# A change to a kernel

A Trainium2 kernel in raw Bass for eight cores. Each change is traced through the code before it is run; then its result is given, and at the end why.

## The inputs

From the reference program:

~~~python
kernel_name = 'mk_seq_preln_d1_jaxref_r4_5c32e5'
_drawn_inputs = setup_inputs
def setup_inputs(seed: int=0):
    np.random.seed(seed)
    _w = jnp.asarray
    def _L0_attn_setup():
        import jax, jax.numpy as jnp
        import numpy as np
        B, T, D, C = (4, 2048, 256, 64)
        key = jax.random.key(seed)
        k1, k2, k3 = jax.random.split(key, 3)
        out = jax.random.normal(k1, (B, T, D), jnp.float32)
        W_write = jax.random.normal(k2, (D, D), jnp.float32) / np.float32(np.sqrt(D))
        W_read = jax.random.normal(k3, (D, D), jnp.float32) / np.float32(np.sqrt(D))
        decay = jnp.float32(4.6)
        log_alpha = jnp.log(jnp.float32(0.03))
        return {'out': out, 'W_write': W_write, 'W_read': W_read, 'decay': decay, 'log_alpha': log_alpha}
    _L0_attn_in = _L0_attn_setup()
    def _L0_ffn_setup():
        import jax, jax.numpy as jnp
        import numpy as np
        HID = 256
        INTER = 1024
        RDIM = 128
        HEADS = 4
        NUM_EXPERTS = 4096
        NUM_KEYS = 128
        TOPK = 8
        B, T = (2, 512)
        key = jax.random.key(seed)
        ks = jax.random.split(key, 8)
        s = lambda fan_in: 1.0 / np.sqrt(fan_in)
        return {'hidden_states': jax.random.normal(ks[0], (B, T, HID), jnp.float32), 'Wq': jax.random.normal(ks[1], (HEADS * RDIM, HID), jnp.float32) * s(HID), 'keys': jax.random.normal(ks[2], (HEADS, NUM_KEYS, 2, RDIM // 2), jnp.float32) * s(RDIM // 2), 'down_embed': jax.random.normal(ks[3], (NUM_EXPERTS, HID), jnp.float32) * 0.02, 'up_embed': jax.random.normal(ks[4], (NUM_EXPERTS, HID), jnp.float32) * 0.02, 'Wg': jax.random.normal(ks[5], (INTER, HID), jnp.float32) * s(HID), 'Wu': jax.random.normal(ks[6], (INTER, HID), jnp.float32) * s(HID), 'Wd': jax.random.normal(ks[7], (HID, INTER), jnp.float32) * s(INTER)}
    _L0_ffn_in = _L0_ffn_setup()
    _d = {'L0_attn_out': _L0_attn_in['out'], 'L0_attn_W_write': _L0_attn_in['W_write'], 'L0_attn_W_read': _L0_attn_in['W_read'], 'L0_attn_decay': _L0_attn_in['decay'], 'L0_attn_log_alpha': _L0_attn_in['log_alpha'], 'L0_ffn_Wq': _L0_ffn_in['Wq'], 'L0_ffn_keys': _L0_ffn_in['keys'], 'L0_ffn_down_embed': _L0_ffn_in['down_embed'], 'L0_ffn_up_embed': _L0_ffn_in['up_embed'], 'L0_ffn_Wg': _L0_ffn_in['Wg'], 'L0_ffn_Wu': _L0_ffn_in['Wu'], 'L0_ffn_Wd': _L0_ffn_in['Wd']}
    _x0 = _d['L0_attn_out']
    _d['L0_attn_out'] = jax.random.normal(jax.random.fold_in(jax.random.key(seed), 1), (8, 512, 256), dtype=_x0.dtype)
    del _x0
    return _d
def setup_inputs(seed=0):
    import zlib
    import numpy as np
    out = dict(_drawn_inputs(seed))
    spreads = {}
    factors = {'L0_ffn_Wq': 8.0, 'L0_ffn_keys': 8.0, 'L0_ffn_down_embed': 8.0, 'L0_ffn_up_embed': 8.0}
    for name, (base, spread) in spreads.items():
        noise = np.random.default_rng([zlib.crc32(name.encode()), seed]).standard_normal(out[name].shape)
        drawn = base * np.exp(spread * noise) if base else spread * noise
        out[name] = jnp.asarray(drawn.astype(out[name].dtype))
    for name, factor in factors.items():
        out[name] = (out[name] * factor).astype(out[name].dtype)
    return out
~~~

## The kernel

This version passes the check below. Parts that the changes do not touch are left out, as marked.

~~~python
from contextlib import ExitStack
import concourse.bass as bass
from concourse import mybir
ALU = mybir.AluOpType
ACT = mybir.ActivationFunctionType
F32, F16, BF16, I32, U32 = mybir.dt.float32, mybir.dt.float16, mybir.dt.bfloat16, mybir.dt.int32, mybir.dt.uint32
AX_X = mybir.AxisListType.X
NCORES = 8
P = 128
T, D = 512, 256
NQ = T // P
KC = D // P
INTER = 1024
NIC = INTER // P
HEADS, NK, TOPK, HALF = 4, 128, 8, 64
PICKS = HEADS * TOPK
NE = 4096
NI = NE // P
EPS = 1e-5
X_SCALE = 2.0 ** 10
W_SCALE = 2.0 ** 14
P_SCALE = 2.0 ** 12
HALVES = ((0, 0), (0, 1), (1, 0))
EXPONENT = 0x7F800000
PIECE = 1024
NPIECE = 2 * KC * NE // PIECE
NDOWN = NPIECE // 2
BLOCKS = NI // NDOWN
NCHUNK = 4
CHUNK = P // NCHUNK
BUILD = CHUNK // 2
QUARTER = CHUNK // 4
LANES = 4
A_LANES = 2
PER_GROUP = 2 * BUILD * NI
ROW_WORDS = NQ * PER_GROUP // 2
NQUARTER = P // QUARTER
def dense_kernel(nc, x, wwrite, wreadT, scalars, wq, keys, down, up, wg, wu, wd,
                 ident_d, diffs_d, causal_d, iota_d, rank_d, out):
    ctx = ExitStack()
    with ctx:
        def sbuf(name, cols, dt=F32):
            return ctx.enter_context(nc.sbuf_tensor(name, [P, cols], dt))
        sems = {}
        def sem(name):
            if name not in sems:
                sems[name] = ctx.enter_context(nc.semaphore(name))
            return sems[name]
        class Region:
            def __init__(self, whole, start=0):
                self.whole, self.at = whole, start
            def take(self, n, dt=F32):
                words = n if dt in (F32, I32, U32) else n // 2
                v = self.whole[:, self.at:self.at + words]
                self.at += words
                assert self.at <= self.whole.shape[1], self.at
                return v if dt == F32 else v.bitcast(dt)
        embs = sbuf("embs", NPIECE * PIECE)
        raw_emb = embs[:, :]
        parts = embs[:, :].bitcast(F16).rearrange("p (m s c) -> p m s c", m=NPIECE, s=2)
        def down_w(s, k, i):
            at = k * BLOCKS * P + (i % BLOCKS) * P
            return parts[:, i // BLOCKS, s, at:at + P]
        def up_piece(s, m):
            if s == 1:
                return parts[:, NDOWN + m, 0]
            if m < 2:
                return homes[:, m]
            return parts[:, NDOWN + m - 2, 1]
        def up_w(s, i):
            at = (i % BLOCKS) * D
            return up_piece(s, i // BLOCKS)[:, at:at + D]
        a = Region(embs, NDOWN * PIECE)
        xin = a.take(NQ * D).rearrange("p (q d) -> p q d", q=NQ)
# ... lines 75 to 87 left out
        BLOCKS_RAW, BLOCKS_MLP = s.at // T, 20
        e = Region(zone, s.at)
        wq_sb = e.take(4 * D).rearrange("p (g d) -> p g d", g=4)
        keys_sb = e.take(4 * NK).rearrange("p (g k) -> p g k", g=4)
# ... lines 92 to 107 left out
        def a_rows(n, part, g):
            whole = a_sb[:, n].rearrange("p u (s b i r) -> p u s b i r", s=2, b=BUILD // A_LANES, r=A_LANES)
            return whole[:, :, part, g // A_LANES, :, g % A_LANES]
        def b_rows(n, g):
            return b_sb[:, n].rearrange("p (b j r) -> p b j r", b=BUILD // LANES, r=LANES)[:, g // LANES, :, g % LANES]
        late = sbuf("late", 5 * KC * INTER // 2)
        wgu_s = late[:, 0:4 * KC * INTER // 2].bitcast(F16).rearrange("p (s g k n) -> p s g k n", s=2, g=2, k=KC)
        s = Region(late)
        hit, hit_key = (s.take(2 * NQ * PICKS * 8, F16).rearrange("p (m k r) -> p m k r", k=8, r=8) for _ in range(2))
        s = Region(late)
        g32 = s.take(2 * QUARTER * P)
        xperm = s.take(NCHUNK * D).rearrange("p (c d) -> p c d", c=NCHUNK)
        P_LATE = s.at
        p_late = [s.take(NI // 2 * QUARTER * NQ).rearrange("p (i t) -> p i t", i=NI // 2) for _ in range(4)]
        NSCALED = 3
        scaled_sb = sbuf("scaled", NSCALED * PIECE)
        scaled = scaled_sb[:, :].rearrange("p (n c) -> p n c", c=PIECE)
        homes = scaled[:, 2].bitcast(F16).rearrange("p (n c) -> p n c", n=2)
        squared = [scaled[:, n].bitcast(BF16) for n in (0, 1, 0, 1, 2, 2, 2)]
        squared += [late[:, P_LATE + n * PIECE:P_LATE + (n + 1) * PIECE].bitcast(BF16) for n in (0, 1, 0)]
        small = sbuf("small", 6104)
        s = Region(small)
        x2s = s.take(2 * KC * T, F16).rearrange("p (s k t) -> p s k t", s=2, k=KC)
        x1 = s.take(NQ * D).rearrange("p (q d) -> p q d", q=NQ)
        p_late += [x1[:, 2 * n:2 * n + 2].rearrange("p q d -> p (q d)").rearrange("p (i t) -> p i t", i=NI // 2) for n in range(2)]
        hit_p = small[:, s.at:s.at + PER_GROUP].bitcast(F16).rearrange("p (n s b i r) -> p n s b i r", n=2, s=2, b=BUILD // A_LANES, r=A_LANES)
        top = s.take(2 * NQ * HEADS * TOPK).rearrange("p (g q h k) -> p g q h k", g=2, q=NQ, h=HEADS)
        topi = s.take(2 * NQ * HEADS * TOPK, U32).rearrange("p (g q h k) -> p g q h k", g=2, q=NQ, h=HEADS)
        comb = s.take(HEADS * 64).rearrange("p (h a b) -> p h a b", h=HEADS, a=TOPK)
        best = s.take(NQ * PICKS).rearrange("p (q h k) -> p q h k", q=NQ, h=HEADS)
        besti = s.take(NQ * PICKS, U32)
        rank_of = s.take(2 * NQ * PICKS, U32).rearrange("p (n c) -> p n c", n=2)
        pick = rank_of.bitcast(F32)
        topf = s.take(2 * NQ * HEADS * TOPK, F16).rearrange("p (m r) -> p m r", r=8)
        past = s.take(NQ * PICKS)
        esub = s.take(NQ * PICKS)
        esum = s.take(NQ * HEADS)
        table = s.take(3 * NQ * PICKS).rearrange("p (n c) -> p n c", n=3)
        tab16 = s.take(4 * P, F16).rearrange("p (n t) -> p n t", n=4)
        hit_i = s.take(BUILD * NI, F16).rearrange("p (b i r) -> p b i r", b=BUILD // A_LANES, r=A_LANES)
        stats = s.take(NQ * 6).rearrange("p (q n) -> p q n", q=NQ)
        mv = s.take(NQ * 2).rearrange("p (q n) -> p q n", q=NQ)
        half_var, std, r0, r1, step, shift = (s.take(NQ) for _ in range(6))
        ident = s.take(P)
        rank = s.take(TOPK)
        scal = s.take(96)
        warm = s.take(P + 512, F16)
        ones = s.take(P)
        iota = warm[:, 0:P * LANES].rearrange("p (j r) -> p j r", r=LANES)
        psum = ctx.enter_context(nc.psum_tensor("psum", [P, 8 * 512], F32))
        def bank(n, count=1):
            return psum[:, 512 * n:512 * (n + count)]
        PAIR = (0, 4, 6, 2)
        SCORE_BANK = (4, 5, 0, 1)
        FOLD_BANK = (6, 7, 0, 1)
        WARM_UP = 25
        LATE_BUILDS = 5
        UP_BANK = (2, 3)
        DOWN_BANK = (6, 3)
        TABLE_BANK = 5
        KEY_SUM_BANK, W_SUM_BANK, TABLE_SUM_BANK = 6, 2, (5, 3)
        Z_BANKS = 3
        def z_bank(i):
            return bank((0, 1, 4 if i < 2 * BLOCKS else 2)[i % Z_BANKS])
        def col(n, k=1):
            return scal[:, n:n + k]
        KF, WG, WU, WD_, DN0, DN, UP, WQ, KEY = range(9)
        mx, mxr, pw, rp, ws = (10 * n for n in range(5))
        SIM_OUT, GATE_IN, H_SCALE, MLP_OUT, Z_IN0, Z_IN, PROB, EXP_OUT = range(50, 58)
        DEC, LA, NEG, POS, NAB, EXPN, LNN, LOGG, ALPHA, EPSILON = range(60, 70)
        SQUARES = 72
        UNUSED = 80
        def weight_parts(m):
            return (kf_s[:, m].rearrange("p k n -> p (k n)"), wgu_s[:, m, 0].rearrange("p k n -> p (k n)"),
                    wgu_s[:, m, 1].rearrange("p k n -> p (k n)"), wd_s[:, m].rearrange("p c d -> p (c d)"))
        LOOK = NDOWN * PIECE // 4
        DOWN_AFTER, TABLES_AFTER = (7, 19), 10
        DOWN_SUM_AFTER, UP_SUM_AFTER = 2, 17
        UP_PIECE_AFTER = (19, 20, 21, 24, 27, 29, 30, 31)
        SCATTER_AFTER = (15, 15, 18, 19, 20, 22, 26, 28)
        SCATTERS_AFTER_UP = (0, 0, 0, 2)
        EXP_AFTER = 6
        H_AFTER = (1, 2)
        DOWN_PIECE_AFTER = (3, 5, 8, 12, 16, 19)
        UP_SQUARES_AFTER = (10, 14)
        KEEP_AFTER = (16, 17, 19, 19, 21, 23)
        EARLY = 6
        ITEMS = [(n // 4, n % 4, range(0, NI // 2)) for n in range(EARLY)]
        ITEMS += [(0, n, range(NI // 2 + h * NI // 4, NI // 2 + (h + 1) * NI // 4)) for h in range(2) for n in range(4)]
        ITEMS += [(1, n, range(0, NI)) for n in (2, 3)] + [(1, n, range(NI // 2, NI)) for n in (0, 1)]
        THIRD, LAST_CUT, WHOLE, ALL_WHOLE = EARLY, EARLY + 4, EARLY + 8, len(ITEMS)
        ITEMS += [(c, e, range(0, NI)) for c in range(2, NCHUNK) for e in range(4)]
        BUILD_AFTER = (ALL_WHOLE - 1, ALL_WHOLE + 1, ALL_WHOLE + 3)
        def g_part(part, k):
            c, e, blocks = ITEMS[k]
            return g_s[:, c % 2, part, blocks[0]:blocks[-1] + 1, e * QUARTER * NQ:(e + 1) * QUARTER * NQ]
        def g_full(k):
            n = len(ITEMS[k][2]) * QUARTER * NQ
            if n < PIECE:
                at = k % 4 * PIECE // 2
                return g32[:, at:at + n].rearrange("p (i t) -> p i t", t=QUARTER * NQ)
            place = k - WHOLE + 2 if k < ALL_WHOLE else (k - ALL_WHOLE) % 4
            whole = g32[:, place * PIECE:(place + 1) * PIECE] if place < 2 else scaled[:, place - 2]
            return whole.rearrange("p (i t) -> p i t", t=QUARTER * NQ)
        def before(k):
            return k - 1 if k == ALL_WHOLE else k - 4
        def g_low_done(engine, k):
            engine.wait_ge(sem("g_lo"), k + 1)
        def g_ready(engine, c, first):
            k = {0: 3, NI // 2: THIRD + 3, 3 * NI // 4: LAST_CUT + 3}[first] if c == 0 else ALL_WHOLE + 4 * c - 5
            engine.wait_ge(sem("g_hi"), k + 1)
            g_low_done(engine, k)
        def g_low(engine, k):
            return engine.tensor_tensor(g_part(1, k), g_full(k), g_part(0, k), ALU.subtract)
        block = ctx.enter_context(nc.Block())
        @block.sync
        def _(sp):
            sp.dma_start(xin[:, 0:2].rearrange("p q d -> p (q d)"), x[:, 0:2 * D]).then_inc(sem("x_in0"), 16)
            sp.dma_start(col(DEC, 2), scalars).then_inc(sem("scal_in"), 16)
            sp.dma_start(ident, ident_d).then_inc(sem("ident_in"), 16)
            for dst, src in ((ww_sb, wwrite), (wr_sb, wreadT)):
                sp.dma_start(dst.rearrange("p k d -> p (k d)"), src).then_inc(sem("mat_in"), 16)
            sp.dma_start(diffs, diffs_d).then_inc(sem("diffs_in"), 16)
            sp.dma_start(wq_sb.rearrange("p g d -> p (g d)"), wq).then_inc(sem("wq_in"), 16)
            sp.dma_start(keys_sb.rearrange("p g k -> p (g k)"), keys).then_inc(sem("key_in"), 16)
            sp.dma_start(causal, causal_d).then_inc(sem("causal_in"), 16)
            sp.dma_start(raw_gu[:, 0:KC * INTER], wg).then_inc(sem("gate_in"), 16)
            sp.dma_start(raw_gu[:, KC * INTER:], wu).then_inc(sem("up_in"), 16)
            sp.dma_start(raw_wd, wd).then_inc(sem("wd_in"), 16)
            for n in range(4):
                sp.dma_start(raw_emb[:, n * LOOK:(n + 1) * LOOK], down[:, n * LOOK:(n + 1) * LOOK]).then_inc(sem(f"dn_in{n}"), 16)
            sp.wait_ge(sem("warmed"), 1)
            for dst, src in ((iota.rearrange("p j r -> p (j r)"), iota_d), (rank, rank_d)):
                sp.dma_start(dst, src).then_inc(sem("const_in"), 16)
            sp.wait_ge(sem("x2_lo"), 2 * KC)
            for n in range(4):
                at = NDOWN * PIECE + n * LOOK
                sp.dma_start(raw_emb[:, at:at + LOOK], up[:, n * LOOK:(n + 1) * LOOK]).then_inc(sem(f"upw_in{n}"), 16)
            sp.wait_ge(sem("gu_full"), NIC)
            for c in range(NCHUNK):
                for q in range(NQ):
                    sp.dma_start(xperm[q:P:NQ, c], x1[c * CHUNK:(c + 1) * CHUNK, q]).then_inc(sem("perm_in"), 16)
            for n in range(NQUARTER // 2):
                sp.wait_ge(sem("rows_built"), n + 1)
                if n < 2:
                    sp.wait_ge(sem("a_zero"), n + 1)
                else:
                    sp.wait_ge(sem("p_full"), 2 * (n - 2) + 2)
                rows = hit_p[:, n % 2].rearrange("p s b i r -> p (s b i r)")
                for u in range(NQ):
                    sp.dma_start(a_sb[u * PICKS:(u + 1) * PICKS, n % 2, u], rows[u * PICKS:(u + 1) * PICKS]).then_inc(sem(f"a_in{n % 2}"), 16)
            for c in range(NCHUNK):
                sp.wait_ge(sem("fin"), c + 1)
                sp.dma_start(out[c * P:(c + 1) * P], xperm[:, c]).then_inc(sem("stored"), 16)
            sp.wait_ge(sem("stored"), 16 * NCHUNK)
        @block.tensor
        def _(pe):
            def three(dst, stat, mov, ks=KC):
                n = 0
                for k in range(ks):
                    for s, m in HALVES:
                        last = pe.matmul(dst, stat(s, k), mov(m, k), start=(n == 0), stop=(n == 3 * ks - 1))
                        n += 1
                return last
# ... lines 272 to 275 left out
            def fold_attention(ec):
                pe.wait_ge(sem("mat_in"), 32)
                for k in range(KC):
                    last = pe.matmul(bank(2)[:, ec * D:(ec + 1) * D], ww_sb[:, k, ec * P:(ec + 1) * P], wr_sb[:, k, :],
                                     start=(k == 0), stop=(k == KC - 1))
                last.then_inc(sem("wc_full"), 1)
            def fold_keys(dc):
                for g in range(4):
                    for n in range(2):
                        own = slice(n * HALF, (n + 1) * HALF)
                        last = pe.matmul(bank(FOLD_BANK[2 * dc + n])[:, g * NK:(g + 1) * NK],
                                         wq_sb[own, g, dc * P:(dc + 1) * P], keys_sb[own, g, :], start=True, stop=True)
                        if g == 3:
                            last.then_inc(sem("kf_full"), 1)
            def transposed(dst, src, half, done):
                for q in (2 * half, 2 * half + 1):
                    for kc in range(KC):
                        at = (2 * kc + q % 2) * P
                        last = pe.transpose(dst[:, at:at + P], src[:, q, kc * P:(kc + 1) * P], ident)
                last.then_inc(sem(done), 1)
            pe.wait_ge(sem("ident_in"), 16)
# ... lines 297 to 309 left out
            def summed(dst, src, done):
                pe.matmul(dst, ones, src, start=True, stop=True).then_inc(sem(done), 1)
# ... lines 312 to 330 left out
            def second_transpose(half):
                pe.wait_ge(sem("x2n_first"), half + 1)
                if half == 0:
                    pe.wait_ge(sem("x2n_second"), 1)
                transposed(bank(2 + half), x2n, half, "t2_full")
# ... lines 336 to 400 left out
            def tables():
                pe.wait_ge(sem("indices"), 1)
                pe.wait_ge(sem("probs"), 1)
                for m in range(3):
                    last = pe.transpose(bank(TABLE_BANK)[:, m * P:(m + 1) * P], table[:, m, :], ident)
                last.then_inc(sem("tab_full"), 1)
            def scatter(n):
# ... lines 408 to 413 left out
                else:
                    pe.wait_ge(sem("p_used"), n - 1)
                    if n - 2 < EARLY:
                        pe.wait_ge(sem("p_late"), n - 1)
                for t in range(QUARTER):
# ... lines 419 to 437 left out
            for i in range(NI):
                z(i)
                if i == DOWN_SUM_AFTER:
                    pe.wait_ge(sem("squared"), 1)
                    pe.wait_ge(sem("mlp_free"), 6)
                    summed(bank(TABLE_SUM_BANK[0])[:, 0:1], col(mx + DN), "e_summed")
                if i == UP_SUM_AFTER:
                    pe.wait_ge(sem("upw_squared"), 1)
                    pe.wait_ge(sem("dn_scales"), 2)
                    summed(bank(TABLE_SUM_BANK[1])[:, 0:1], col(mx + UP), "e_summed")
                if i == TABLES_AFTER:
                    tables()
                for n, at in enumerate(SCATTER_AFTER):
                    if i == at:
                        scatter(n)
                if i in DOWN_AFTER:
                    mlp_down(DOWN_AFTER.index(i))
            pe.wait_ge(sem("z_out"), NI - 1)
            scattered = len(SCATTER_AFTER)
            for n in range(NQUARTER):
                c, e = n // 4, n % 4
                up_proj(c, range(e * NI // 4, (e + 1) * NI // 4))
                for _ in range(SCATTERS_AFTER_UP[n] if n < len(SCATTERS_AFTER_UP) else 1):
                    if scattered < NQUARTER:
                        scatter(scattered)
                        scattered += 1
        @block.scalar
        def _(act):
            def copy(dst, src, scale=1.0):
                return act.activation(dst, src, ACT.Copy, scale=scale)
            def load_table(func, n):
                act.activation(col(UNUSED + n), col(EPSILON), func).then_inc(sem("table_loaded"), 1)
            def root_of_variance(norm, n):
                tiles = slice(0, NQ) if norm == "ln1" else slice(2 * n, 2 * n + 2)
                act.wait_ge(sem(norm + "_var"), n + 1)
                act.activation(std[:, tiles], mv[:, tiles, 1], ACT.Sqrt, bias=col(EPSILON)).then_inc(sem(norm + "_std"), 1)
            def normalised(norm, n, dst, src, tiles, done):
                act.wait_ge(sem(norm + "_scale"), n + 1)
                for q in tiles:
                    last = act.activation(dst[:, q], src[:, q], ACT.Identity, bias=shift[:, q:q + 1], scale=r1[:, q:q + 1])
                last.then_inc(sem(done), 1)
# ... lines 479 to 492 left out
            def squares(n, src, into):
                if n >= 2:
                    act.wait_ge(sem("squares"), n)
                act.activation(squared[n][:, 0:src.shape[1]], src, ACT.Square, accum_out=into).then_inc(sem("squares"), 1)
# ... lines 497 to 508 left out
            def kf_hi(n):
                act.wait_ge(sem("kf_full"), n + 1)
                copy(kf_s[:, 0, n // 2, n % 2 * 512:(n % 2 + 1) * 512], bank(FOLD_BANK[n]), col(ws + KF)).then_inc(sem("kf_hi"), 1)
            def x2_hi(half):
                act.wait_ge(sem("t2_full"), half + 1)
                copy(x2s[:, 0].rearrange("p k (t q) -> p k q t", q=NQ)[:, :, 2 * half:2 * half + 2],
                     bank(2 + half).rearrange("p (k q t) -> p k q t", k=KC, q=2), X_SCALE).then_inc(sem("x2_hi"), 1)
            def table_squares(n):
                act.wait_ge(sem(f"dn_in{n}" if n < 4 else f"upw_in{n - 4}"), 16)
                squares(3 + n, raw_emb[:, n * LOOK:(n + 1) * LOOK], col(SQUARES + n) if n else col(mx + DN0))
# ... lines 519 to 531 left out
            def sim_out(q):
                for n in range(2):
                    act.wait_ge(sem("sim_full"), 2 * q + n + 1)
                    copy(sim[:, q, 4 * n:4 * n + 4].rearrange("p g k -> p (g k)"), bank(PAIR[q] + n),
                         col(SIM_OUT)).then_inc(sem("sim_out"), 1)
# ... lines 537 to 542 left out
            def silu_gate(c):
                act.wait_ge(sem("gu_full"), c + 1)
                if c >= 2:
                    act.wait_ge(sem("mlp_free"), c - 1)
                act.activation(gate[:, c % 2], bank(PAIR[c % 4]), ACT.Silu, scale=col(GATE_IN)).then_inc(sem("gate"), 1)
            def h_hi(c):
                act.wait_ge(sem("mlp_free"), c + 1)
                copy(h_s[:, 0, c], h32[:, c % 3]).then_inc(sem("h_hi"), 1)
            def emb_hi(m):
                act.wait_ge(sem("dn_scales"), 1 if m < 2 else 2)
                if m >= NSCALED:
                    act.wait_ge(sem("emb_lo"), m - NSCALED + 1)
                copy(scaled[:, m % NSCALED], raw_emb[:, m * PIECE:(m + 1) * PIECE], col(ws + (DN0 if m < 2 else DN))).then_inc(sem("dn_scaled"), 1)
                act.wait_ge(sem("dn_scaled"), m + 1)
                copy(parts[:, m, 0], scaled[:, m % NSCALED]).then_inc(sem("emb_hi"), 1)
            def up_hi_piece(m):
                if m == 0:
                    act.wait_ge(sem("upw_scales"), 1)
                    act.wait_ge(sem("emb_lo"), NDOWN - 2)
                if m >= 2:
                    act.wait_ge(sem("up_piece_lo"), m - 1)
                at = (NDOWN + m) * PIECE
                copy(up_piece(0, m), raw_emb[:, at:at + PIECE], col(ws + UP)).then_inc(sem("up_piece_hi"), 1)
            def silu_of(i):
                act.wait_ge(sem("z_full"), i + 1)
                act.activation(silu_z[:, i], z_bank(i), ACT.Silu, scale=col(Z_IN0 if i < 2 * BLOCKS else Z_IN)).then_inc(sem("z_out"), 1)
            def keep_late(n):
                act.wait_ge(sem("p_used"), n + 1)
                if n == 4:
                    act.wait_ge(sem("perm_in"), 16 * NCHUNK * NQ)
                copy(p_late[n], bank(4 + 2 * (n % 2), 2).rearrange("p (t i) -> p i t", i=NI)[:, NI // 2:]).then_inc(sem("p_late"), 1)
            def g_hi(k):
                act.wait_ge(sem("g32"), k + 1)
                if k == 0:
                    act.wait_ge(sem("z_full"), NI // 2)
                if k == 4:
                    act.wait_ge(sem("z_full"), 3 * NI // 4)
                if k == WHOLE:
                    act.wait_ge(sem("z_full"), NI)
                if ITEMS[k][0] >= 2:
                    act.wait_ge(sem("up"), ITEMS[k][0] - 1)
                copy(g_part(0, k), g_full(k)).then_inc(sem("g_hi"), 1)
            sim_out(2)
            sim_out(3)
            silu_gate(0)
            act.wait_ge(sem("down_scaled"), 1)
            copy(down_hi, raw_wd).then_inc(sem("down_hi"), 1)
            silu_gate(1)
            emb_hi(0)
            table_squares(1)
            for c in range(2, NIC):
                h_hi(c - 2)
                silu_gate(c)
                if c in (3, 5):
                    table_squares((c + 1) // 2)
                if c == 4:
                    emb_hi(1)
            act.wait_ge(sem("gate_lo"), 1)
            act.wait_ge(sem("up_lo"), 1)
            act.wait_ge(sem("down_lo"), 1)
            for i in range(NI):
                if i == BLOCKS_RAW:
                    act.wait_ge(sem("h_lo"), NIC)
                if i == BLOCKS_MLP:
                    act.wait_ge(sem("down_full"), 2)
                silu_of(i)
                if i == TABLES_AFTER:
                    act.wait_ge(sem("tab_full"), 1)
                    copy(tab16[:, 0:2], bank(TABLE_BANK)[:, 0:2 * P].rearrange("p (n t) -> p n t", n=2)).then_inc(sem("tab_ij"), 1)
                    copy(tab16[:, 2], bank(TABLE_BANK)[:, 2 * P:3 * P], P_SCALE).then_inc(sem("tab_hi"), 1)
                if i in H_AFTER:
                    h_hi(NIC - 2 + H_AFTER.index(i))
                if i in DOWN_PIECE_AFTER:
                    emb_hi(2 + DOWN_PIECE_AFTER.index(i))
                if i == EXP_AFTER:
                    act.wait_ge(sem("esub"), 1)
                    act.activation(esub, esub, ACT.Exp).then_inc(sem("exped"), 1)
                    load_table(ACT.Silu, 4)
                for n, at in enumerate(UP_SQUARES_AFTER):
                    if i == at:
                        table_squares(4 + n)
                if i in UP_PIECE_AFTER:
                    up_hi_piece(UP_PIECE_AFTER.index(i))
                for n, at in enumerate(KEEP_AFTER):
                    if i == at:
                        keep_late(n)
                        g_hi(n)
            for k in range(EARLY, len(ITEMS)):
                g_hi(k)
        @block.vector
        def _(dve):
            def chained(name):
                count = [0]
                def link(ins):
                    count[0] += 1
                    ins.then_inc(sem(name), 1)
                    dve.wait_ge(sem(name), count[0])
                return link
            def split(dst, src, scale, hi):
                return dve.scalar_tensor_tensor(dst, src, scale, hi, ALU.mult, ALU.subtract)
            def step_past():
                dve.sem_inc(sem("dve_steps"), 1)
            def moments(src, tiles):
                for q in tiles:
                    last = dve.bn_stats(stats[:, q], src[:, q])
                return last
            def variances(norm, left):
                step_past()
                for q in left:
                    last = dve.bn_aggr(mv[:, q], stats[:, q])
                last.then_inc(sem(norm + "_var"), 1)
            def norm_scale(norm, n, tiles, link):
                part = slice(tiles[0], tiles[-1] + 1)
                dve.wait_ge(sem(norm + "_var"), n + 1)
                link(dve.tensor_scalar(half_var[:, part], mv[:, part, 1], EPS, -0.5, ALU.add, ALU.mult))
                dve.wait_ge(sem(norm + "_std"), n + 1)
                link(dve.reciprocal(r0[:, part], std[:, part]))
                link(dve.tensor_tensor(step[:, part], r0[:, part], r0[:, part], ALU.mult))
                link(dve.tensor_tensor(step[:, part], step[:, part], half_var[:, part], ALU.mult))
                link(dve.scalar_tensor_tensor(r1[:, part], step[:, part], 1.5, r0[:, part], ALU.add, ALU.mult))
                dve.scalar_tensor_tensor(shift[:, part], mv[:, part, 0], -1.0, r1[:, part], ALU.mult, ALU.mult).then_inc(sem(norm + "_scale"), 1)
            def normalise(dst, src, tiles, done):
                for q in tiles:
                    last = dve.tensor_scalar(dst[:, q], src[:, q], mv[:, q, 0:1], r1[:, q:q + 1], ALU.subtract, ALU.mult)
                last.then_inc(sem(done), 1)
            def largest(n, v, done):
                dve.tensor_reduce(col(n), v, AX_X, ALU.max, apply_absolute_value=True).then_inc(sem(done), 1)
            def root_scale_steps(first, n, total):
                return (
                    lambda: dve.tensor_scalar(col(mxr + first, n), total, 1e-36, None, ALU.max),
                    lambda: dve.tensor_scalar(col(pw + first, n).bitcast(I32), col(mxr + first, n).bitcast(I32), 1, EXPONENT,
                                              ALU.arith_shift_right, ALU.bitwise_and),
                    lambda: dve.tensor_scalar(col(pw + first, n), col(pw + first, n), 2.0 ** 64, None, ALU.mult),
                    lambda: dve.reciprocal(col(rp + first, n), col(pw + first, n)),
                    lambda: dve.tensor_scalar(col(ws + first, n), col(rp + first, n), W_SCALE, None, ALU.mult),
                )
            def root_scales(first, n, link, total):
                for run in root_scale_steps(first, n, total):
                    link(run())
            def log_gamma():
                dve.wait_ge(sem("ln_scal"), 1)
                dve.scalar_tensor_tensor(col(LOGG), col(POS), -1.0, col(LNN), ALU.mult, ALU.subtract).then_inc(sem("log_gamma"), 1)
# ... lines 685 to 688 left out
            def aggregate(q):
                return dve.bn_aggr(mv[:, q], stats[:, q])
# ... lines 691 to 710 left out
            def masked(s):
                dve.wait_ge(sem("s_full"), s + 1)
                dve.tensor_tensor(att[s], bank(SCORE_BANK[s])[:, 0:T - P * s], decay_tab[:, 0:T - P * s], ALU.mult).then_inc(sem("att"), 1)
# ... lines 714 to 742 left out
            KF_ORDER = (0, 2, 1, 3)
            def kf_low(n):
                at = slice(n % 2 * 512, (n % 2 + 1) * 512)
                dve.wait_ge(sem("kf_hi"), KF_ORDER.index(n) + 1)
                split(kf_s[:, 1, n // 2, at], bank(FOLD_BANK[n]), col(ws + KF), kf_s[:, 0, n // 2, at]).then_inc(sem("kf_lo"), 1)
            def x2_low(half):
                dve.wait_ge(sem("x2_hi"), half + 1)
                for k in range(KC):
                    hi, lo = (x2s[:, m, k].rearrange("p (t q) -> p q t", q=NQ)[:, 2 * half:2 * half + 2] for m in range(2))
                    split(lo, bank(2 + half)[:, 2 * k * P:2 * (k + 1) * P].rearrange("p (q t) -> p q t", q=2), X_SCALE,
                          hi).then_inc(sem("x2_lo"), 1)
            dve.wait_ge(sem("xsum"), 1)
            def after_attention(n):
                dve.wait_ge(sem("r_full"), n + 1)
                dve.tensor_tensor(x1[:, 2 * n:2 * n + 2].rearrange("p q d -> p (q d)"), bank(4 + n),
                                  xin[:, 2 * n:2 * n + 2].rearrange("p q d -> p (q d)"), ALU.add).then_inc(sem("x1"), 1)
                dve.wait_ge(sem("x1"), n + 1)
# ... lines 760 to 799 left out
            def top8_pairs(q):
                dve.wait_ge(sem("top_chain"), 4 * q + 1)
                step_past()
                for g in range(8):
                    last = dve.max_index(topi[:, g // 4, q, g % 4], top[:, g // 4, q, g % 4], sim[:, q, g])
                last.then_inc(sem("top_chain"), 1)
# ... lines 806 to 817 left out
            def hidden(c):
                dve.wait_ge(sem("gate"), c + 1)
                if c >= 3:
                    dve.wait_ge(sem("h_lo"), c - 2)
                dve.scalar_tensor_tensor(h32[:, c % 3], bank(PAIR[c % 4] + 1), col(H_SCALE), gate[:, c % 2],
                                         ALU.mult, ALU.mult).then_inc(sem("mlp_free"), 1)
# ... lines 824 to 846 left out
            def indices():
                dve.wait_ge(sem("picks"), 1)
                dve.tensor_scalar(past, pick[:, 0], float(NI), float(P - 1), ALU.is_ge, ALU.mult).then_inc(sem("past"), 1)
                dve.tensor_scalar(table[:, 0], pick[:, 0], float(NI - 1), None, ALU.min)
                dve.wait_ge(sem("past"), 1)
                dve.tensor_tensor(table[:, 1], pick[:, 1], past, ALU.max).then_inc(sem("indices"), 1)
            def softmax():
                link = chained("softmax_chain")
                dve.wait_ge(sem("exped"), 1)
                e3 = esub.rearrange("p (g k) -> p g k", k=8)
                link(dve.tensor_reduce(esum, e3, AX_X, ALU.add))
                link(dve.reciprocal(esum, esum))
                dve.tensor_tensor(table[:, 2, :].rearrange("p (g k) -> p g k", k=8), e3,
                                  esum.unsqueeze(2).to_broadcast([P, NQ * HEADS, 8]), ALU.mult).then_inc(sem("probs"), 1)
            def add_mlp(half):
                dve.wait_ge(sem("down_full"), half + 1)
                dve.wait_ge(sem("perm_in"), 16 * NCHUNK * NQ)
                for n in (2 * half, 2 * half + 1):
                    last = dve.scalar_tensor_tensor(xperm[:, n], bank(DOWN_BANK[half])[:, (n % 2) * D:(n % 2 + 1) * D], col(MLP_OUT),
                                                    xperm[:, n], ALU.mult, ALU.add)
                last.then_inc(sem("x1_mlp"), 1)
            def build(n):
                t0 = BUILD * n
                if n == 0:
                    dve.wait_ge(sem("tab_ij"), 1)
                else:
                    dve.wait_ge(sem("rows_built"), n)
                if n >= 2:
                    dve.wait_ge(sem(f"a_in{n % 2}"), 16 * NQ * (n // 2))
                def by_token(m, lanes, count):
                    part = tab16[:, m, t0:t0 + BUILD].rearrange("p (b r) -> p b r", r=lanes)
                    return part.unsqueeze(2).to_broadcast([P, BUILD // lanes, count, lanes])
                def counted(lanes, count):
                    return iota[:, 0:count, 0:lanes].unsqueeze(1).to_broadcast([P, BUILD // lanes, count, lanes])
                dve.tensor_tensor(hit_i, counted(A_LANES, NI), by_token(0, A_LANES, NI), ALU.is_equal).then_inc(sem("build_chain"), 1)
                if n == 0:
                    dve.wait_ge(sem("tab_lo"), 1)
                dve.wait_ge(sem("build_chain"), n + 1)
                for part in range(2):
                    last = dve.tensor_tensor(hit_p[:, n % 2, part], hit_i, by_token(2 + part, A_LANES, NI), ALU.mult)
                last.then_inc(sem("rows_built"), 1)
                if n >= 2:
                    dve.wait_ge(sem("p_full"), 2 * (n - 2) + 2)
                dve.tensor_tensor(b_sb[:, n % 2].rearrange("p (b j r) -> p b j r", b=BUILD // LANES, r=LANES), counted(LANES, P),
                                  by_token(1, LANES, P), ALU.is_equal).then_inc(sem("b_built"), 1)
            def product(k):
                c, e, blocks = ITEMS[k]
                n = 4 * c + e
                here = slice(blocks[0], blocks[-1] + 1)
                from_psum = blocks[0] == 0
                if from_psum:
                    dve.wait_ge(sem("p_full"), n + 1)
                else:
                    dve.wait_ge(sem("p_late"), n + 1)
                if k == 0:
                    dve.wait_ge(sem("z_out"), NI // 2)
                if k == THIRD:
                    dve.wait_ge(sem("z_out"), 3 * NI // 4)
                if k == LAST_CUT:
                    dve.wait_ge(sem("z_out"), NI)
                if k == WHOLE:
                    dve.wait_ge(sem("emb_lo"), NDOWN)
                if before(k) >= 0:
                    dve.wait_ge(sem("g_hi"), before(k) + 1)
                    g_low_done(dve, before(k))
                t0 = (c * CHUNK + e * QUARTER) * NQ
                probs = (bank(4 + 2 * (n % 2), 2).rearrange("p (t i) -> p i t", i=NI)[:, here] if from_psum else
                         p_late[n][:, blocks[0] - NI // 2:blocks[-1] + 1 - NI // 2])
                dve.scalar_tensor_tensor(g_full(k), probs, col(PROB), silu_z[:, here, t0:t0 + QUARTER * NQ],
                                         ALU.mult, ALU.mult).then_inc(sem("g32"), 1)
                if from_psum:
                    dve.wait_ge(sem("g32"), k + 1)
                    dve.sem_inc(sem("p_used"), 1)
            def g_lo(k):
                dve.wait_ge(sem("g_hi"), k + 1)
                g_low(dve, k).then_inc(sem("g_lo"), 1)
            def up_lo_piece(m):
                dve.wait_ge(sem("up_piece_hi"), m + 1)
                at = (NDOWN + m) * PIECE
                split(up_piece(1, m), raw_emb[:, at:at + PIECE], col(ws + UP), up_piece(0, m)).then_inc(sem("up_piece_lo"), 1)
            def finish(c):
                dve.wait_ge(sem("up"), c + 1)
                if c == 0:
                    dve.wait_ge(sem("x1_mlp"), 2)
                dve.scalar_tensor_tensor(xperm[:, c], bank(UP_BANK[c % 2])[:, 0:D], col(EXP_OUT), xperm[:, c],
                                         ALU.mult, ALU.add).then_inc(sem("fin"), 1)
            dve.wait_ge(sem("gate_hi"), 1)
            split(gate_lo, raw_gu[:, 0:KC * INTER], col(ws + WG), gate_hi).then_inc(sem("gate_lo"), 1)
            dve.wait_ge(sem("up_hi"), 1)
            split(up_lo, raw_up, col(ws + WU), up_hi).then_inc(sem("up_lo"), 1)
            top8_halves(0)
            dve.tensor_scalar(raw_wd, raw_wd, col(ws + WD_), None, ALU.mult).then_inc(sem("down_scaled"), 1)
            top8_pairs(0)
            top8_best(0)
            hidden(0)
            top8_halves(1)
            hidden(1)
            top8_pairs(1)
            hidden(2)
            top8_best(1)
            hidden(3)
            top8_halves(2)
            hidden(4)
            hidden(5)
            top8_pairs(2)
            dve.wait_ge(sem("squares"), 7)
            dve.tensor_copy(col(SQUARES), col(mx + DN0)).then_inc(sem("first_quarter"), 1)
            dve.wait_ge(sem("first_quarter"), 1)
            dve.tensor_reduce(col(mx + DN), col(SQUARES, 4), AX_X, ALU.add).then_inc(sem("squared"), 1)
            hidden(6)
            top8_best(2)
            hidden(7)
            top8_halves(3)
            link = chained("dn_chain")
            dve.wait_ge(sem("e_summed"), 1)
            root_scales(DN, 1, link, bank(TABLE_SUM_BANK[0])[:, 0:1])
            link(dve.tensor_scalar(col(Z_IN), col(pw + DN), 1.0 / (X_SCALE * W_SCALE), None, ALU.mult))
            link(dve.tensor_scalar(col(PROB), col(rp + DN), 16 / P_SCALE, None, ALU.mult))
            dve.sem_inc(sem("dn_scales"), 1)
            top8_pairs(3)
            top8_best(3)
            ranks()
            select()
            softmax()
            indices()
            def largest_of_up(n):
                dve.wait_ge(sem(f"upw_in{n}"), 16)
                largest(SQUARES + 4 + n, raw_emb[:, NDOWN * PIECE + n * LOOK:NDOWN * PIECE + (n + 1) * LOOK], "up_largest")
            largest_of_up(3)
            dve.wait_ge(sem("tab_hi"), 1)
            split(tab16[:, 3], bank(TABLE_BANK)[:, 2 * P:3 * P], P_SCALE, tab16[:, 2]).then_inc(sem("tab_lo"), 1)
            build(0)
            link = chained("w2_chain")
            link(dve.tensor_tensor(col(MLP_OUT), col(pw + WG), col(pw + WU), ALU.mult))
            link(dve.scalar_tensor_tensor(col(MLP_OUT), col(MLP_OUT), 8 / W_SCALE, col(pw + WD_), ALU.mult, ALU.mult))
            add_mlp(0)
            build(1)
            largest_of_up(2)
            dve.wait_ge(sem("up_largest"), 2)
            dve.tensor_tensor(col(SQUARES + 6, 2), col(SQUARES + 6, 2), col(SQUARES + 6, 2), ALU.mult).then_inc(sem("up_largest"), 1)
            dve.wait_ge(sem("up_largest"), 3)
            dve.wait_ge(sem("squares"), 9)
            dve.tensor_reduce(col(mx + UP), col(SQUARES + 4, 4), AX_X, ALU.add).then_inc(sem("upw_squared"), 1)
            build(2)
            product(0)
            product(1)
            link = chained("upw_chain")
            dve.wait_ge(sem("e_summed"), 2)
            root_scales(UP, 1, link, bank(TABLE_SUM_BANK[1])[:, 0:1])
            link(dve.tensor_scalar(col(EXP_OUT), col(pw + DN), 1.0 / 16, None, ALU.mult))
            link(dve.scalar_tensor_tensor(col(EXP_OUT), col(EXP_OUT), 1.0 / W_SCALE, col(pw + UP), ALU.mult, ALU.mult))
            dve.sem_inc(sem("upw_scales"), 1)
            product(2)
            g_lo(0)
            product(3)
            g_lo(1)
            build(3)
            up_lo_piece(0)
            up_lo_piece(1)
            g_lo(2)
            product(4)
            g_lo(3)
            product(5)
            add_mlp(1)
            up_lo_piece(2)
            build(4)
            up_lo_piece(3)
            g_lo(4)
            g_lo(5)
            up_lo_piece(4)
            up_lo_piece(5)
            product(6)
            product(7)
            product(8)
            product(9)
            g_lo(6)
            g_lo(7)
            up_lo_piece(6)
            g_lo(8)
            g_lo(9)
            up_lo_piece(7)
            for k in range(LAST_CUT, len(ITEMS)):
                product(k)
                if k not in (LAST_CUT, ALL_WHOLE):
                    g_lo(k - 1)
                if k == ALL_WHOLE - 1:
                    g_lo(k)
                if k in BUILD_AFTER:
                    build(LATE_BUILDS + BUILD_AFTER.index(k))
                if k in (ALL_WHOLE + 1, ALL_WHOLE + 5):
                    finish(ITEMS[k][0] - 2)
            g_lo(len(ITEMS) - 1)
            finish(NCHUNK - 2)
            finish(NCHUNK - 1)
        @block.gpsimd
        def _(pool):
            pool.wait_ge(sem("xhat_first"), 1)
            pool.wait_ge(sem("xhat_second"), 1)
            pool.tensor_tensor(xin, xin, xhat, ALU.add).then_inc(sem("xsum"), 1)
            pool.wait_ge(sem("causal_in"), 16)
            pool.wait_ge(sem("decay_exp"), 1)
            pool.tensor_tensor(decay_tab[:, 0:P], decay_tab[:, 0:P], causal, ALU.mult).then_inc(sem("decay_tab"), 1)
            kf_hi, gate_hi, up_hi, down_hi = weight_parts(0)
            kf_lo, gate_lo, up_lo, down_lo = weight_parts(1)
            pool.wait_ge(sem("down_hi"), 1)
            pool.tensor_tensor(down_lo, raw_wd, down_hi, ALU.subtract).then_inc(sem("down_lo"), 1)
            def emb_lo(m):
                pool.wait_ge(sem("emb_hi"), m + 1)
                pool.tensor_tensor(parts[:, m, 1], scaled[:, m % NSCALED], parts[:, m, 0], ALU.subtract).then_inc(sem("emb_lo"), 1)
            def h_lo(c):
                pool.wait_ge(sem("h_hi"), c + 1)
                pool.tensor_tensor(h_s[:, 1, c], h32[:, c % 3], h_s[:, 0, c], ALU.subtract).then_inc(sem("h_lo"), 1)
            def zero_rows(n):
                pool.wait_ge(sem("sim_full") if n == 0 else sem("topped"), 8 if n == 0 else 2)
                pool.memset(one_hot[:, n * ROW_WORDS:(n + 1) * ROW_WORDS], 0.0).then_inc(sem("a_zero"), 1)
            emb_lo(0)
            for c in range(NIC):
                h_lo(c)
                if c == 0:
                    zero_rows(0)
                if c == 2:
                    emb_lo(1)
                if c == 4:
                    zero_rows(1)
            emb_lo(2)
            pool.wait_ge(sem("indices"), 1)
            for m in range(3, NDOWN):
                emb_lo(m)
def kernel(L0_attn_out, L0_attn_W_write, L0_attn_W_read, L0_attn_decay, L0_attn_log_alpha, L0_ffn_Wq,
           L0_ffn_keys, L0_ffn_down_embed, L0_ffn_up_embed, L0_ffn_Wg, L0_ffn_Wu, L0_ffn_Wd):
    import numpy as np
    import concourse.bacc as bacc
    from concourse import mybir as mb
    from concourse.bass_utils import run_bass_kernel_spmd
    def rows128(w):
        w = np.asarray(w)
        return np.ascontiguousarray(w.reshape(-1, 128, w.shape[1]).transpose(1, 0, 2).reshape(128, -1))
    def two_halves(w):
        return np.ascontiguousarray(w.reshape(2, 4, HALF, -1).transpose(0, 2, 1, 3).reshape(2 * HALF, -1))
    def one(v):
        return np.ascontiguousarray(np.broadcast_to(np.asarray(v).reshape(1, 1), (128, 1)))
    down = np.asarray(L0_ffn_down_embed).reshape(NDOWN, BLOCKS * P, KC, P).transpose(3, 0, 2, 1).reshape(P, -1)
    lane, tok = np.arange(128)[:, None], np.arange(T)[None, :]
    shared = [
# ... lines 1091 to 1108 left out
    arrays, args = {}, [nc.dram_tensor("in_x", [P, NQ * D], F32, kind="ExternalInput").ap()]
    for name, arr in shared:
        arrays[f"in_{name}"] = arr
        args.append(nc.dram_tensor(f"in_{name}", arr.shape, mb.dt.from_np(arr.dtype), kind="ExternalInput").ap())
    args.append(nc.dram_tensor("out_0", [T, D], F32, kind="ExternalOutput").ap())
# ... lines 1114 to 1119 left out
~~~

## The check

Each version is built for the chip and then run in the instruction-level simulator with its race detector on. The run must end, and the outputs must be finite and agree with the reference within bounds. A version can fail by a data race, a semaphore race, a deadlock, NaN or inf, wrong values, a read of memory that it has not written, or a refusal by the build. The simulator fills memory that was never written with NaN and refuses most reads of bytes that still belong to an earlier tile.

## Change 1, to the kernel above

~~~diff
--- before.py
+++ after.py
@@ -161,7 +161,6 @@
         SCORE_BANK = (4, 5, 0, 1)
         FOLD_BANK = (6, 7, 0, 1)
         WARM_UP = 25
-        LATE_BUILDS = 5
         UP_BANK = (2, 3)
         DOWN_BANK = (6, 3)
         TABLE_BANK = 5
@@ -182,22 +181,24 @@
                     wgu_s[:, m, 1].rearrange("p k n -> p (k n)"), wd_s[:, m].rearrange("p c d -> p (c d)"))
         LOOK = NDOWN * PIECE // 4
         DOWN_AFTER, TABLES_AFTER = (7, 19), 10
-        DOWN_SUM_AFTER, UP_SUM_AFTER = 2, 17
-        UP_PIECE_AFTER = (19, 20, 21, 24, 27, 29, 30, 31)
-        SCATTER_AFTER = (15, 15, 18, 19, 20, 22, 26, 28)
-        SCATTERS_AFTER_UP = (0, 0, 0, 2)
+        DOWN_SUM_AFTER, UP_SUM_AFTER = 2, 18
+        UP_PIECE_AFTER = (19, 19, 21, 22, 24, 26, 28, 29)
+        SCATTER_AFTER = (15, 15, 17, 18, 20, 21, 25, 27)
+        SCATTERS_AFTER_UP = (0, 1, 1, 0)
+        THIRD_AFTER = 28
         EXP_AFTER = 6
         H_AFTER = (1, 2)
-        DOWN_PIECE_AFTER = (3, 5, 8, 12, 16, 19)
-        UP_SQUARES_AFTER = (10, 14)
+        DOWN_PIECE_AFTER = (3, 5, 8, 18, 19, 21)
+        UP_SQUARES_AFTER = (10, 15)
         KEEP_AFTER = (16, 17, 19, 19, 21, 23)
         EARLY = 6
         ITEMS = [(n // 4, n % 4, range(0, NI // 2)) for n in range(EARLY)]
-        ITEMS += [(0, n, range(NI // 2 + h * NI // 4, NI // 2 + (h + 1) * NI // 4)) for h in range(2) for n in range(4)]
-        ITEMS += [(1, n, range(0, NI)) for n in (2, 3)] + [(1, n, range(NI // 2, NI)) for n in (0, 1)]
-        THIRD, LAST_CUT, WHOLE, ALL_WHOLE = EARLY, EARLY + 4, EARLY + 8, len(ITEMS)
+        ITEMS += [(0, n, range(NI // 2, 3 * NI // 4)) for n in range(4)]
+        ITEMS += [(1, n, range(0, NI)) for n in (2, 3)]
+        ITEMS += [(0, n, range(3 * NI // 4, NI)) for n in range(4)]
+        ITEMS += [(1, n, range(NI // 2, NI)) for n in (0, 1)]
+        THIRD, WHOLE, LAST_CUT, ALL_WHOLE = EARLY, EARLY + 4, EARLY + 6, len(ITEMS)
         ITEMS += [(c, e, range(0, NI)) for c in range(2, NCHUNK) for e in range(4)]
-        BUILD_AFTER = (ALL_WHOLE - 1, ALL_WHOLE + 1, ALL_WHOLE + 3)
         def g_part(part, k):
             c, e, blocks = ITEMS[k]
             return g_s[:, c % 2, part, blocks[0]:blocks[-1] + 1, e * QUARTER * NQ:(e + 1) * QUARTER * NQ]
@@ -621,13 +622,17 @@
                 for n, at in enumerate(UP_SQUARES_AFTER):
                     if i == at:
                         table_squares(4 + n)
-                if i in UP_PIECE_AFTER:
-                    up_hi_piece(UP_PIECE_AFTER.index(i))
+                for m, at in enumerate(UP_PIECE_AFTER):
+                    if i == at:
+                        up_hi_piece(m)
                 for n, at in enumerate(KEEP_AFTER):
                     if i == at:
                         keep_late(n)
                         g_hi(n)
-            for k in range(EARLY, len(ITEMS)):
+                if i == THIRD_AFTER:
+                    for k in range(THIRD, WHOLE):
+                        g_hi(k)
+            for k in range(WHOLE, len(ITEMS)):
                 g_hi(k)
         @block.vector
         def _(dve):
@@ -902,9 +907,8 @@
                     dve.wait_ge(sem("z_out"), NI // 2)
                 if k == THIRD:
                     dve.wait_ge(sem("z_out"), 3 * NI // 4)
-                if k == LAST_CUT:
+                if k == WHOLE:
                     dve.wait_ge(sem("z_out"), NI)
-                if k == WHOLE:
                     dve.wait_ge(sem("emb_lo"), NDOWN)
                 if before(k) >= 0:
                     dve.wait_ge(sem("g_hi"), before(k) + 1)
@@ -981,61 +985,83 @@
             link(dve.scalar_tensor_tensor(col(MLP_OUT), col(MLP_OUT), 8 / W_SCALE, col(pw + WD_), ALU.mult, ALU.mult))
             add_mlp(0)
             build(1)
+            product(0)
+            product(1)
             largest_of_up(2)
             dve.wait_ge(sem("up_largest"), 2)
             dve.tensor_tensor(col(SQUARES + 6, 2), col(SQUARES + 6, 2), col(SQUARES + 6, 2), ALU.mult).then_inc(sem("up_largest"), 1)
             dve.wait_ge(sem("up_largest"), 3)
             dve.wait_ge(sem("squares"), 9)
             dve.tensor_reduce(col(mx + UP), col(SQUARES + 4, 4), AX_X, ALU.add).then_inc(sem("upw_squared"), 1)
-            build(2)
-            product(0)
-            product(1)
+            product(2)
+            g_lo(0)
             link = chained("upw_chain")
             dve.wait_ge(sem("e_summed"), 2)
             root_scales(UP, 1, link, bank(TABLE_SUM_BANK[1])[:, 0:1])
             link(dve.tensor_scalar(col(EXP_OUT), col(pw + DN), 1.0 / 16, None, ALU.mult))
             link(dve.scalar_tensor_tensor(col(EXP_OUT), col(EXP_OUT), 1.0 / W_SCALE, col(pw + UP), ALU.mult, ALU.mult))
             dve.sem_inc(sem("upw_scales"), 1)
-            product(2)
-            g_lo(0)
             product(3)
             g_lo(1)
+            build(2)
             build(3)
             up_lo_piece(0)
-            up_lo_piece(1)
             g_lo(2)
             product(4)
             g_lo(3)
+            up_lo_piece(1)
+            add_mlp(1)
             product(5)
-            add_mlp(1)
             up_lo_piece(2)
             build(4)
+            g_lo(4)
             up_lo_piece(3)
-            g_lo(4)
+            for k in range(THIRD, WHOLE):
+                product(k)
             g_lo(5)
             up_lo_piece(4)
             up_lo_piece(5)
-            product(6)
-            product(7)
-            product(8)
-            product(9)
-            g_lo(6)
-            g_lo(7)
+            build(5)
+            for k in range(THIRD, WHOLE):
+                g_lo(k)
+            product(10)
+            product(11)
             up_lo_piece(6)
-            g_lo(8)
-            g_lo(9)
             up_lo_piece(7)
-            for k in range(LAST_CUT, len(ITEMS)):
-                product(k)
-                if k not in (LAST_CUT, ALL_WHOLE):
-                    g_lo(k - 1)
-                if k == ALL_WHOLE - 1:
-                    g_lo(k)
-                if k in BUILD_AFTER:
-                    build(LATE_BUILDS + BUILD_AFTER.index(k))
-                if k in (ALL_WHOLE + 1, ALL_WHOLE + 5):
-                    finish(ITEMS[k][0] - 2)
-            g_lo(len(ITEMS) - 1)
+            product(12)
+            product(13)
+            g_lo(10)
+            g_lo(11)
+            g_lo(12)
+            product(14)
+            g_lo(13)
+            product(15)
+            g_lo(14)
+            product(16)
+            g_lo(15)
+            product(17)
+            g_lo(16)
+            g_lo(17)
+            product(18)
+            product(19)
+            g_lo(18)
+            build(6)
+            finish(0)
+            product(20)
+            g_lo(19)
+            product(21)
+            g_lo(20)
+            build(7)
+            product(22)
+            g_lo(21)
+            product(23)
+            g_lo(22)
+            finish(1)
+            product(24)
+            g_lo(23)
+            product(25)
+            g_lo(24)
+            g_lo(25)
             finish(NCHUNK - 2)
             finish(NCHUNK - 1)
         @block.gpsimd
~~~

### Trace

1. The hunks in order.
   - Constants: `LATE_BUILDS` and `BUILD_AFTER` go. `UP_SUM_AFTER` 17→18. `UP_PIECE_AFTER`, `SCATTER_AFTER`, `SCATTERS_AFTER_UP`, `DOWN_PIECE_AFTER` and `UP_SQUARES_AFTER` are retimed. `THIRD_AFTER = 28` is new.
   - `ITEMS`: the whole items of chunk 1 move ahead of the last quarter cuts of chunk 0. `WHOLE` and `LAST_CUT` change value.
   - ScalarE: the up-piece test becomes an enumeration, `g_hi(6..9)` moves to i = 28, and the final loop starts at `WHOLE`.
   - `product`: the `z_out` NI wait moves to `k == WHOLE`.
   - VectorE: the order of products, builds, `g_lo`, `up_lo_piece` and `add_mlp(1)` is rewritten. Semaphores touched include `g32`, `g_hi`, `g_lo`, `p_used`, `p_late`, `p_full`, `up_piece_hi/lo`. Buffers include `g32`, `scaled`, `late`, `g_s`, banks 3 to 7.

2. Index arithmetic. P = 128, CHUNK = 32, QUARTER = 8, NI = 32, and one quarter spans 8*4 = 32 tokens. EARLY = 6, THIRD = 6, WHOLE = 10, LAST_CUT = 12, ALL_WHOLE = 18, `len(ITEMS)` = 26. Items 0-5 are low halves, 6-9 are chunk 0 blocks 16-23, 10-11 are whole items (1,2) and (1,3), 12-15 are chunk 0 blocks 24-31, 16-17 are chunk 1 blocks 16-31, and 18-25 are whole. `g_ready` maps to k = 3, 9, 15 for chunk 0, and ALL_WHOLE - 1 = 17 for chunk 1. Each is the last item of its group, so the counts agree.

3. Do the `g_full` slots still fit `before`? Small items sit at `k % 4 * 512` in the 2048 words of `g32`. Items 10 and 11 get place 2 and 3, that is `scaled[:, 0]` and `scaled[:, 1]`. Item 12 reuses slot 0 from item 8, and `before(12)` = 8. Item 14 reuses slot 2 from item 6, while `before(14)` = 10. The counts rise in item order, so 11 covers item 6. Item 18 covers slots 0 and 1, used last by 16 and 17, and waits for 17; `g_lo(17)` is printed ahead of `product(18)`. Item 19 covers slots 2 and 3, used last by 14 and 15, and waits for 15. The slots close.

4. Does moving `product(0)` and `product(1)` ahead of `dve.wait_ge(sem("squares"), 9)` expose `late`? `squared[7]` is the first 1024 words after P_LATE, the place of `p_late[0]` and `p_late[1]`. `squares(8)` starts with `act.wait_ge(sem("squares"), n)`, n = 8, so `squares(7)` is complete before `keep_late(0)` at i = 16. `squared[8]` lies under `p_late[2]` and `p_late[3]`; `keep_late(2)` needs `p_used` 3, and `product(2)` follows the wait for 9. Closed.

5. Do down pieces arrive in time? `emb_hi(5)`, `(6)`, `(7)` come at i = 18, 19, 21; piece m serves blocks 4m to 4m+3, so z(20), z(24), z(28) need them, after those points. `up_hi_piece(0)` writes `homes`, which is `scaled[:, 2]`, last used by down piece 5; its wait `emb_lo` ≥ 6 covers that. At i = 19 `emb_hi(6)` precedes `up_hi_piece(0)`, and `emb_lo(5)` depends only on `emb_hi(5)` and `indices`. No cycle there. The duplicate 19 in `UP_PIECE_AFTER` is handled by the enumeration.

6. VectorE, first trips.
   - `product(0)`: `p_full` 1 from scatter(0) at i = 15, `z_out` 16 from ScalarE i = 15. `product(1)`: `p_full` 2.
   - scatter(2) at i = 17 needs `p_used` 1 and `p_late` 1; `keep_late(0)` is at ScalarE i = 16, which needs `z_full` 17, given by z(16).
   - The up sum at i = 18 needs `upw_squared`, issued before `product(2)`. `product(2)` needs scatter(2), already passed.
   - scatter(3) at i = 18 needs `p_used` 2 and `p_late` 2 (ScalarE i = 17). `product(3)` needs `p_full` 4. All can be met.
   - `g_lo(0)` and `g_lo(1)` need `g_hi` 1 and 2, from ScalarE i = 16 and 17.

7. VectorE, middle trips.
   - `build(2)` needs `p_full` 2, `build(3)` needs 4: both reached.
   - `up_lo_piece(0)` needs ScalarE i = 19, where `up_hi_piece(0)` waits for `upw_scales`, already given. The two `keep_late` calls at 19 need `p_used` 3 and 4, given by products 2 and 3.
   - `product(4)` needs scatter(4) at i = 20 and `g_lo` 1. `up_lo_piece(1)` needs the second up piece of i = 19.
   - `g_hi(4)` at ScalarE i = 21 waits for `z_full` 24. With three z banks rotating, z(23) reuses the bank of z(20), already evacuated. The body of `z` is left out, so its exact wait is not checked.
   - `product(5)` needs `p_full` 6, from scatter(5) at i = 21, and `g_lo` 2.
   - `g_hi(5)` at ScalarE i = 23 follows `product(5)`. Then `up_lo_piece(2)`, `build(4)`, `g_lo(4)` and `up_lo_piece(3)` have their producers at i = 21 and 22.
   The queue reaches the new loop with `g_lo` at 5, from `g_lo(0)` to `g_lo(4)`.

8. The new loop `for k in range(THIRD, WHOLE): product(k)` runs k = 6, 7, 8, 9 before the next printed line `g_lo(5)`. Inside `product`, `if before(k) >= 0:` waits for `g_hi` ≥ `before(k) + 1` and calls `g_low_done(dve, before(k))`, that is `engine.wait_ge(sem("g_lo"), k + 1)` with `before(k)` as the argument.
   - k = 6: `before` = 2, `g_lo` ≥ 3. Met.
   - k = 7: `before` = 3, `g_lo` ≥ 4. Met.
   - k = 8: `before` = 4, `g_lo` ≥ 5. Met exactly by the moved `g_lo(4)`.
   - k = 9: `before` = 5, `g_lo` ≥ 6. Only five increments have been issued.
   Can anything else supply the sixth? The increment is in `g_lo(k)`, `g_low(dve, k).then_inc(sem("g_lo"), 1)`, which is VectorE code. GpSimd's printed program has no call of `g_low`, and none of the other printed code increments this semaphore. The sixth increment is `g_lo(5)`, behind `product(9)` on the same in-order queue. VectorE waits for itself.
   In the earlier version `g_lo(4)` and `g_lo(5)` both stood ahead of `product(6)`, so the same wait was met. The wait exists because item 9 reuses slot 1 of `g32`, last held by item 5.

9. Does the stall spread? ScalarE at i = 28 runs `g_hi(6..9)`; `g_hi(9)` waits for `g32` ≥ 10, which only `product(9)` gives. Even before that, the up piece at i = 26 (m = 5) waits for `up_piece_lo` 4, which is met, but m = 6 at i = 28 needs 5, from `up_lo_piece(4)`, behind the stuck product. So ScalarE stops, then TensorE, then the stores.

10. The rest, briefly. Bank 3 holds the up sum and then `mlp_down(1)`; the ordering lines are left out (mlp_down, scatter), so nothing is claimed. `SCATTERS_AFTER_UP` still sums to 2 before the single steps, so 16 scatters are issued. `build(5)` to `build(7)` keep the required `p_full` counts 8, 10, 12, but are never reached.

11. Weighing: the slots, the late buffer and the down pieces close. The wait in `product(9)` for `g_lo` ≥ 6 precedes its only printed producer `g_lo(5)` in program order on one queue, on every schedule and independent of timing. A hang is the forecast, met before any output is stored.

Verdict before the run: it deadlocks (chance of passing: 3 in 100).

### Result

The version deadlocked.

~~~text
DeadlockException: Deadlock detected!
simulate(): machine quiescent with 18 timeline(s) still parked — deadlock:
  core 0 I-124: parked on SemWait { wait: SyncWait { sync_type: semaphore, id: 124, ant_name: Some("rows_built"), wait_mode: sem_ge_imm, wait_value: Some(6), wait_reg: None }, receive_overhead_ns: 0 }
  core 0 I-1805: parked on SemWait { wait: SyncWait { sync_type: semaphore, id: 185, ant_name: Some("up_piece_lo"), wait_mode: sem_ge_imm, wait_value: Some(5), wait_reg: None }, receive_overhead_ns: 8 }
  core 0 I-2376: parked on SemWait { wait: SyncWait { sync_type: semaphore, id: 184, ant_name: Some("g_lo"), wait_mode: sem_ge_imm, wait_value: Some(6), wait_reg: None }, receive_overhead_ns: 7 }
[cut]
~~~

## Trying a fix

Step 8 found it: I-2376 waits for `g_lo` 6 in `product(9)`, ahead of `g_lo(5)`. I-1805, `up_piece_lo` 5, and I-124, `rows_built` 6, await `up_lo_piece(4)` and `build(5)` behind it. The cut message hides the rest. Only `g_lo(5)` must move ahead of the loop.

~~~diff
--- before.py
+++ after.py
@@ -1017,7 +1017,7 @@
             g_lo(4)
             up_lo_piece(3)
+            g_lo(5)
             for k in range(THIRD, WHOLE):
                 product(k)
-            g_lo(5)
             up_lo_piece(4)
             up_lo_piece(5)
~~~

`g_lo(5)` needs `g_hi` 6, from ScalarE at i = 23 after `product(5)`, already issued. Six `g_lo` counts then precede `product(9)`. The later products find their counts: `product(14)` 11, `product(18)` 18, `product(25)` 22. Scatters 8 and 9 get `p_used` 7 and 8 from products 10 and 11. The remaining risk is a race in the left-out aliasing of `g_s` and the banks, exposed by the retimed pieces. Chance of passing: 83 in 100.

The patched version passed the check.

The run confirms the move for the simulator; on a chip the patched version was not run. The patch cures the fault and leaves each slot wait in place. "Only `g_lo(5)` must move ahead of the loop" is too strong: a place between `product(8)` and `product(9)` gives the sixth count too. The place chosen gives up an overlap, since products 6 to 8 now also stand behind the wait for `g_hi(5)`. The forecast's aliasing doubt was a guess at left-out lines.

## Why change 1 failed

The rule comes from the code: a wait whose only increment lies later in the same in-order stream cannot be met. Before the change, `g_lo(4)` and `g_lo(5)` both stood above `product(6)`, so each slot that items 8 and 9 reuse was released in time. The Trainium skill calls the VectorE queue strict FIFO, so a chip would hang too (not run).

The trace in hindsight. The forecast was right, and step 8 decided it. Step 9's ScalarE wait, for m = 6 at i = 28, is confirmed by the message, and so is step 10's remark that `build(5)` is never reached. Step 9's stop of TensorE is not among the printed lines of the message. Steps 5 to 7 and 10 lean in places on left-out bodies (`z`, scatter, mlp_down). The patched version settles those doubts for the simulator only: the bank 3 handover, the z banks, and the slots after item 9. The run showed no second fault.

To carry over. When waits are reordered on a queue that alone gives the increments they count, as with the products and their `g_lo` steps here, compute for each wait the count it needs and compare it with the increments that stand above it, at every trip of a newly formed loop.
